# A change to a kernel

A Trainium2 kernel in Tile. Each change is traced through the code before it is run; then its result is given, and at the end why.

## The inputs

From the reference program:

~~~python
kernel_name = 'mk_xattn_ffn_d2_seqx_r4_43a457'
~~~

The reference program's inputs, by name, type and shape:

~~~text
x: float32 [16, 256, 256]
ctx_1024: float32 [16, 256, 256]
L0_xattn_igate_w: float32 [8, 768]
L0_xattn_igate_b: float32 [8]
L0_xattn_fgate_w: float32 [8, 768]
L0_xattn_fgate_b: float32 [8]
L0_xattn_ln_scale: float32 [256]
L0_ffn_gate_w: float32 [16, 256]
L0_ffn_Wg: float32 [16, 512, 256]
L0_ffn_Wu: float32 [16, 512, 256]
L0_ffn_Wd: float32 [16, 256, 512]
L0_ffn_Ws_g: float32 [512, 256]
L0_ffn_Ws_u: float32 [512, 256]
L0_ffn_Ws_d: float32 [256, 512]
L1_ffn_Wg: float32 [256, 8]
L1_ffn_bg: float32 [8]
L1_ffn_W1: float32 [8, 256, 1024]
L1_ffn_b1: float32 [8, 1024]
L1_ffn_W2: float32 [8, 1024, 256]
L1_ffn_b2: float32 [8, 256]
L1_ffn_gamma: float32 [256]
L1_ffn_beta: float32 [256]
~~~

## The kernel

This version passes the check below. Parts that the changes do not touch are left out, as marked.

~~~python
from contextlib import ExitStack
import concourse.bass as bass
import concourse.tile as tile
from concourse import mybir
from concourse.masks import make_identity
from concourse._compat import with_exitstack
F32 = mybir.dt.float32
U32 = mybir.dt.uint32
I32 = mybir.dt.int32
DRAM = bass.MemoryType.DRAM
AF = mybir.ActivationFunctionType
ALU = mybir.AluOpType
AX = mybir.AxisListType
PSUM = bass.MemoryType.PSUM
P = 128
B, S, D = 16, 256, 256
HB = B // 2
NT = B * S // P
NH, DH = 8, 32
E0, F0, CAP = 16, 512, 32
E1, H1 = 8, 1024
LN_EPS = 1e-5
CELL_EPS = 1e-6
BIG = 1e30
TT = 256
NJ = B * S * 2 // TT + E1 - 1
NU = B * S * 2 // TT + E1 // 2
NE = -((E1 * (TT - 1) - B * S) // TT)
RS = B * S
XROWS = E1 * RS + E1 * TT
INIT = 512
XW = D + 2
PK_B1 = 2 * H1 + (H1 // P) * D
PK_B2 = PK_B1 + H1 // P
PK = PK_B2 + D
LOWEST = -3e38
ENGINES = {getattr(mybir.EngineType, e) for e in ("PE", "Activation", "DVE", "SP")}
@with_exitstack
def xattn_ffn_kernel(ctx: ExitStack, tc: tile.TileContext, ins, out: bass.AP):
    nc = tc.nc
    x_d, ctx_d, ctxT_d = ins["x"], ins["ctx"], ins["ctxT"]
    const = ctx.enter_context(tc.tile_pool(name="const", bufs=1))
    stat = ctx.enter_context(tc.tile_pool(name="stat", bufs=2))
    xs = const.tile([P, NT, D], F32, name="xs")
# ... lines 45 to 47 left out
    ident = const.tile([P, P], F32, name="ident")
    make_identity(nc, ident)
    causal = const.tile([P, 3, P], F32, name="causal")
# ... lines 51 to 56 left out
    ones = const.tile([P, S], F32, name="ones")
    nc.vector.memset(ones, 1.0)
    iota_s = const.tile([P, S], F32, name="iota_s")
    nc.gpsimd.iota(iota_s, pattern=[[1, S]], base=0, channel_multiplier=0,
                   allow_small_or_imprecise_dtypes=True)
    iota_p = const.tile([P, 2], F32, name="iota_p")
    nc.gpsimd.iota(iota_p, pattern=[[P, 2]], base=0, channel_multiplier=1,
                   allow_small_or_imprecise_dtypes=True)
    before_m = const.tile([P, P], F32, name="before_m")
# ... lines 66 to 70 left out
    ones_m = const.tile([P, P], F32, name="ones_m")
    nc.vector.memset(ones_m, 1.0)
    idf = const.tile([P, NT], F32, name="idf")
    nc.gpsimd.iota(idf, pattern=[[P, NT]], base=0, channel_multiplier=1,
                   allow_small_or_imprecise_dtypes=True)
    dram = ctx.enter_context(tc.tile_pool(name="dram", bufs=1, space=DRAM))
    xg_d = dram.tile([XROWS, XW], F32, name="xg_d")
    acc_d = dram.tile([B * S + INIT, 2 * D], F32, name="acc_d")
    blank = const.tile([P, INIT // P, XW], F32, name="blank")
# ... lines 80 to 95 left out
    bmask = const.tile([P, HB], F32, name="bmask")
    nc.vector.tensor_reduce(bmask, ident.rearrange("p (b e) -> p b e", e=E0), AX.X, ALU.add)
    jmask = const.tile([P, 4], F32, name="jmask")
    nc.vector.tensor_tensor(jmask, bmask[:, 0:4], bmask[:, 4:8], ALU.add)
    gmask = const.tile([P, 2, E0], F32, name="gmask")
    nc.vector.tensor_reduce(gmask, ident.rearrange("p (n j e) -> p n e j", n=2, j=4), AX.X,
                            ALU.add)
    base = const.tile([P, 2], F32, name="base")
# ... lines 104 to 106 left out
    slot_i = [const.tile([P, 2, E0], U32, name=f"slot_i{k}") for k in range(2)]
    slot_w = [const.tile([P, 2, E0], F32, name=f"slot_w{k}") for k in range(2)]
    rwT = const.tile([P, 2, 32], F32, name="rwT")
    nc.vector.memset(rwT, 0.0)
    nc.sync.dma_start(rwT[:, :, 0:E0], ins["gate_wT"].rearrange("(c p) e -> p c e", p=P))
    wg = const.tile([P, 2, E1], F32, name="wg1")
    bg = const.tile([P, E1], F32, name="bg1")
    nc.sync.dma_start(wg, ins["Wg1"].rearrange("(c p) e -> p c e", p=P))
    nc.sync.dma_start(bg, ins["bg"].partition_broadcast(P))
    gam = const.tile([P, D], F32, name="gam")
    bet = const.tile([P, D], F32, name="bet")
    nc.sync.dma_start(gam, ins["gamma"].partition_broadcast(P))
    nc.sync.dma_start(bet, ins["beta"].partition_broadcast(P))
    start = const.tile([P, E1], F32, name="start")
    nc.vector.tensor_scalar(start, iota_s[:, 0:E1], float(RS), None, ALU.mult)
    def rsqrt_v(var, n, name, pool=None):
        ve = stat.tile([P, n], F32, tag="rv_ve", name=f"{name}_ve", padded_shape=[P, NT])
        nc.vector.tensor_scalar(ve, var, LN_EPS, None, ALU.add)
        hi = stat.tile([P, n], I32, tag="rv_hi", name=f"{name}_hi", padded_shape=[P, NT])
        nc.vector.tensor_scalar(hi, ve.bitcast(I32), 1, None, ALU.logical_shift_right)
        if pool is None:
            r = stat.tile([P, n], F32, tag="rv_r", name=f"{name}_r", padded_shape=[P, NT])
        else:
            r = pool.tile([P, n], F32, tag=f"rv_{name[:2]}", name=f"{name}_r", bufs=4)
        nc.vector.tensor_scalar(r.bitcast(I32), hi, -1.0, float(0x5F3759DF), ALU.mult, ALU.add)
        t = stat.tile([P, n], F32, tag="rv_t", name=f"{name}_t", padded_shape=[P, NT])
# ... lines 133 to 137 left out
    def stats(mv, i, src):
        st = stat.tile([P, 6], F32, tag="bnst", name="bnst", bufs=6)
        nc.vector.bn_stats(st, src)
        nc.vector.bn_aggr(mv[:, i, :], st)
    def new_mv(name):
        return stat.tile([P, NT, 2], F32, tag="mv", name=name)
    def normalize(dst, src, mv, r, i):
        nc.vector.tensor_scalar(dst, src, mv[:, i, 0:1], r[:, i : i + 1], ALU.subtract, ALU.mult)
    mv2 = new_mv("mv2")
    with ExitStack() as ph:
        wide = ph.enter_context(tc.tile_pool(name="a_wide", bufs=1))
        qT = wide.tile([P, 2, B, S], F32, name="qT")
        ctxT = wide.tile([P, 2, B, S], F32, name="ctxT")
        gw = wide.tile([P, 6, 2 * NH], F32, name="gw")
        gw4 = wide.tile([P, 4, 32], F32, name="gw4")
        gb = wide.tile([P, 1], F32, name="gb")
        lnsc = wide.tile([P, D], F32, name="lnsc")
# ... lines 155 to 165 left out
        cneg = wide.tile([P, P], F32, name="cneg")
# ... lines 167 to 171 left out
        bmk = wide.tile([P, 4, DH], F32, name="bmk")
# ... lines 173 to 181 left out
        La = wide.tile([P, B, P], F32, name="La")
        Rm = wide.tile([P, 4, P], F32, name="Rm")
# ... lines 184 to 195 left out
        w1T = wide.tile([P, P], F32, name="w1T")
        nmT = wide.tile([P, 2, P], F32, name="nmT")
        sel = wide.tile([P, 4, 32], F32, name="sel")
# ... lines 199 to 201 left out
        gq = wide.tile([P, P], F32, name="gq")
        with ExitStack() as pg:
            gp = pg.enter_context(tc.tile_pool(name="g_sb", bufs=1))
            qp = pg.enter_context(tc.tile_pool(name="g_q", bufs=3))
            ps_t = pg.enter_context(tc.tile_pool(name="g_pst", bufs=3, space=PSUM))
            ps_g = pg.enter_context(tc.tile_pool(name="g_psg", bufs=1, space=PSUM))
            for k in range(4):
                mv1 = gp.tile([P, 8, 2], F32, tag="mv1", name=f"mv1_{k}", bufs=2)
# ... lines 210 to 212 left out
                nr1 = gp.tile([P, 8], F32, tag="nr1", name=f"nr1_{k}", bufs=2)
                nc.vector.scalar_tensor_tensor(nr1, mv1[:, :, 0], -1.0, r1, ALU.mult, ALU.mult)
                for b in range(4 * k, 4 * k + 4):
                    q = qp.tile([P, 2, D], F32, tag="q", name=f"q_{b}")
# ... lines 217 to 220 left out
                    pt = ps_t.tile([P, 2, S], F32, tag="pt", name=f"pt_{b}")
# ... lines 222 to 228 left out
            gps = ps_g.tile([P, 2, 512], F32, name="gps")
# ... lines 230 to 239 left out
            gs = gp.tile([P, 4, S], F32, name="gs")
            nc.scalar.activation(gs.rearrange("p b s -> p (b s)"),
                                 gps.rearrange("p k c -> p (k c)"), AF.Identity, bias=gb)
            g_d = dram.tile([2, P, S], F32, name="g_d")
# ... lines 244 to 249 left out
            ig = gp.tile([P, S], F32, name="ig")
            fg = gp.tile([P, S], F32, name="fg")
            nc.sync.dma_start(fg, g_d[1])
            nc.sync.dma_start(ig, g_d[0])
            ef = gp.tile([P, S], F32, name="ef")
# ... lines 255 to 257 left out
            lf = gp.tile([P, S], F32, name="lf")
            nc.vector.scalar_tensor_tensor(lf, fg, 0.0, ef, ALU.min, ALU.subtract)
            cs = gp.tile([P, S], F32, name="cs")
            nc.vector.tensor_tensor_scan(cs, ones, lf, 0.0, ALU.mult, ALU.add)
            aa = gp.tile([P, S], F32, name="aa")
            nc.vector.tensor_tensor(aa, ig, cs, ALU.subtract)
            Mx = gp.tile([P, S], F32, name="Mx")
            nc.vector.tensor_tensor_scan(Mx, aa, aa, LOWEST, ALU.max, ALU.max)
            nM = gp.tile([P, S], F32, name="nM")
            nc.vector.tensor_scalar(nM, Mx, -1.0, None, ALU.mult)
            a_d = dram.tile([2, P, S], F32, name="a_d")
# ... lines 269 to 279 left out
            nm = gp.tile([P, S], F32, name="nm")
            nc.vector.tensor_tensor(nm, cs, Mx, ALU.add)
            w1 = gp.tile([P, P], F32, name="w1")
# ... lines 283 to 285 left out
            pw = ps_t.tile([P, 2, S], F32, tag="pt", name="pw1")
# ... lines 287 to 292 left out
        with ExitStack() as pa:
            dp = pa.enter_context(tc.tile_pool(name="at_d", bufs=2))
            cp = pa.enter_context(tc.tile_pool(name="at_c", bufs=3))
            sp = pa.enter_context(tc.tile_pool(name="at_s", bufs=2))
            hp = pa.enter_context(tc.tile_pool(name="at_h", bufs=3))
            np_ = pa.enter_context(tc.tile_pool(name="at_n", bufs=2))
            ps_a = pa.enter_context(tc.tile_pool(name="at_psa", bufs=2, space=PSUM))
            ps_q = pa.enter_context(tc.tile_pool(name="at_psq", bufs=2, space=PSUM))
            ps_m = pa.enter_context(tc.tile_pool(name="at_psm", bufs=2, space=PSUM))
            dts, cts, qks, hts, nss, cks, sts = {}, {}, {}, {}, {}, {}, {}
            zcs = [wide.tile([P, 2, 4, 32], F32, name=f"zc_{k}") for k in range(2)]
            for zc in zcs:
                nc.gpsimd.memset(zc, 0.0)
            def fetch(b):
                ck = cp.tile([P, 2, D], F32, tag="ck", name=f"ck_{b}")
                nc.sync.dma_start(ck, ctx_d[b].rearrange("(t p) d -> p t d", p=P))
                cks[b] = ck
            def state(b):
                ck, pairs = cks[b], slice(b * NH, (b + 1) * NH)
                v1 = sp.tile([P, 2, P + 4], F32, tag="v1", name=f"v1_{b}")
# ... lines 313 to 320 left out
                st = ps_m.tile([P, 2, 256], F32, tag="m", name=f"st_{b}")
# ... lines 322 to 324 left out
                gbc = ps_m.tile([P, 2, 256], F32, tag="m", name=f"gbc_{b}")
# ... lines 326 to 332 left out
                bd = sp.tile([P, 2, P], F32, tag="bd", name=f"bd_{b}")
# ... lines 334 to 344 left out
                qg = sp.tile([P, 2, P], F32, tag="qg", name=f"qg_{b}")
                nc.vector.tensor_tensor(qg, qT[:, :, b, P:S], gbc[:, :, 0:P], ALU.mult)
                sts[b] = bd, zc, qg
            def decay(b, u):
                if u == 0:
                    dts[b] = dp.tile([P, 4, 4, P], F32, tag="dt", name=f"dt_{b}")
                rows = slice(32 * u, 32 * u + 4 + B)
                ar = ps_a.tile([P, 4, P], F32, tag="ar", name=f"ar_{b}_{u}")
# ... lines 353 to 361 left out
            def scores(b):
                for p in range(2):
                    qk = ps_q.tile([P, 2, 4, P], F32, tag="qk", name=f"qk_{b}_{p}")
                    for u in range(4):
                        c, cols = u // 2, slice((u % 2) * P, (u % 2 + 1) * P)
                        for j in range(2):
                            rows = slice(DH * (2 * p + j), DH * (2 * p + j + 1))
                            nc.tensor.matmul(qk[:, j, u, :], ctxT[rows, c, b, cols],
                                             qT[rows, c, b, cols], start=True, stop=True)
                    qks[b, p] = qk
            def weigh(b):
                ct = dp.tile([P, 4, 4, P], F32, tag="ct", name=f"ct_{b}")
                for p in range(2):
                    two = slice(2 * p, 2 * p + 2)
                    nc.vector.scalar_tensor_tensor(
                        ct[:, two].rearrange("p j u s -> p (j u s)"),
                        qks.pop((b, p)).rearrange("p j u s -> p (j u s)"), DH ** -0.5,
                        dts[b][:, two].rearrange("p j u s -> p (j u s)"), ALU.mult, ALU.mult,
                    )
                cts[b] = ct
            def values(b):
                ct, ck = cts.pop(b), cks.pop(b)
                bd, zc, qg = sts.pop(b)
                hT = ps_m.tile([P, 2, S], F32, tag="m", name=f"hT_{b}")
                for c in range(2):
                    for th in range(2):
                        cols = slice(th * P, (th + 1) * P)
                        if th:
                            for j in range(4):
                                rows = slice(DH * j, DH * (j + 1))
                                nc.tensor.matmul(hT[rows, c, cols], bd[:, c, rows], qg[:, c, :],
                                                 start=True, stop=False)
                        for j in range(4):
                            rows = slice(DH * j, DH * (j + 1))
                            nc.tensor.matmul(
                                hT[rows, c, cols],
                                ck[:, th, c * P + DH * j : c * P + DH * (j + 1)],
                                ct[:, j, 2 * c + th, :], start=(th == 0), stop=True,
                            )
                hs = hp.tile([P, 2, S], F32, tag="hs", name=f"hs_{b}")
                nc.scalar.copy(hs, hT)
                hts[b] = hs
                ns = ps_m.tile([P, P], F32, tag="m", name=f"ns_{b}", padded_shape=[P, 512])
                for i in range(6):
                    for j in range(4):
                        rows = slice(DH * j, DH * (j + 1))
                        if i < 4:
                            lhs, rhs = sel[:, i, :], ct[:, j, i, :]
                        else:
                            lhs, rhs = zc[:, i - 4, j, :], qg[:, i - 4, :]
                        nc.tensor.matmul(ns[rows, :], lhs, rhs, start=(i == 0), stop=(i == 5))
                nb = hp.tile([P, P], F32, tag="nb", name=f"nb_{b}")
                nc.scalar.copy(nb, ns)
                nss[b] = nb
            hhs = {}
            def finish(b):
                g = b // 4
                pt = ps_m.tile([P, 2, 2, P], F32, tag="m", name=f"ht_{b}")
# ... lines 420 to 423 left out
                pd = ps_m.tile([P, 4, 32], F32, tag="m", name=f"pd_{b}", padded_shape=[P, 16, 32])
                nc.tensor.transpose(pd.rearrange("p j i -> p (j i)"), nss.pop(b), ident)
                sums = pd[:, :, 0:4].rearrange("p j (c t) -> p t c j", c=2)
                nmb = nmT[:, :, b * NH : (b + 1) * NH].rearrange("p t (c j) -> p t c j", c=2)
                den = np_.tile([P, 2, 2, 4], F32, tag="den", name=f"den_{b}")
                for th in range(2):
                    nc.vector.tensor_tensor(den[:, th], sums[:, th], nmb[:, th], ALU.max)
                    nc.vector.scalar_tensor_tensor(den[:, th], sums[:, th], -1.0, den[:, th],
                                                   ALU.mult, ALU.max)
                nc.vector.tensor_scalar(den, den, CELL_EPS, None, ALU.add)
                nc.vector.reciprocal(den, den)
                if b % 4 == 0:
                    hhs[g] = (np_.tile([P, 8, D], F32, tag="hh", name=f"hh_{g}"),
                              np_.tile([P, 8, 2], F32, tag="mvh", name=f"mvh_{g}"))
                hh, mvh = hhs[g]
                i = 2 * (b % 4)
                nc.vector.tensor_tensor(
                    hh[:, i : i + 2, :].rearrange("p t (h e) -> p t h e", e=DH),
                    pt.rearrange("p t c (j e) -> p t (c j) e", e=DH),
                    den.rearrange("p t c j -> p t (c j)").unsqueeze(3).to_broadcast([P, 2, NH, DH]),
                    ALU.mult,
                )
# ... lines 446 to 450 left out
                nrh = np_.tile([P, 8], F32, tag="nrh", name=f"nrh_{g}")
                nc.vector.scalar_tensor_tensor(nrh, mvh[:, :, 0], -1.0, rh, ALU.mult, ALU.mult)
                for bb in range(4):
# ... lines 454 to 458 left out
                    nc.gpsimd.tensor_tensor(
                        hh[:, two, :], hh[:, two, :], lnsc.unsqueeze(1).to_broadcast([P, 2, D]),
                        ALU.mult,
                    )
# ... lines 463 to 490 left out
    h2_d = [dram.tile([HB * S, D], F32, name=f"h2_d{k}") for k in range(2)]
    x2_d = [dram.tile([HB * S, D], F32, name=f"x2_d{k}") for k in range(2)]
    acc_v = acc_d[0 : B * S, :].rearrange("(n p) (c d) -> p n c d", p=P, c=2)
    work = ctx.enter_context(ExitStack())
    work.enter_context(tc.manual_schedule(engines=ENGINES))
    keep = work.enter_context(tc.tile_pool(name="keep", bufs=1, reuse_waits="tile"))
    big = work.enter_context(tc.tile_pool(name="big", bufs=3, reuse_waits="tile"))
    wp = work.enter_context(tc.tile_pool(name="e_w", bufs=2, reuse_waits="tile"))
    xp = work.enter_context(tc.tile_pool(name="e_x", bufs=3, reuse_waits="tile"))
    hid = work.enter_context(tc.tile_pool(name="e_hid", bufs=2, reuse_waits="tile"))
    cp = work.enter_context(tc.tile_pool(name="l_ctx", bufs=3, reuse_waits="tile"))
    qp = work.enter_context(tc.tile_pool(name="l_q", bufs=4, reuse_waits="tile"))
    tp = work.enter_context(tc.tile_pool(name="t_tmp", bufs=2, reuse_waits="tile"))
    sg = work.enter_context(tc.tile_pool(name="t_stage", bufs=6, reuse_waits="tile"))
    ps_t = work.enter_context(tc.tile_pool(name="pst", bufs=1, space=PSUM, reuse_waits="tile"))
    ps_m = work.enter_context(tc.tile_pool(name="psm", bufs=3, space=PSUM, reuse_waits="tile"))
    ps_o = work.enter_context(tc.tile_pool(name="pso", bufs=2, space=PSUM, reuse_waits="tile"))
    ps_a = work.enter_context(tc.tile_pool(name="psa", bufs=2, space=PSUM, reuse_waits="tile"))
    now, later = [0], {}
    front = []
    def in_turn(*group):
        for i in group:
            for before in front:
                tc.add_manual_dep(
                    i.ins, before.ins.name,
                    mybir.DependencyInfo(mybir.DependencyClass.NoSync,
                                         mybir.DependencyReason.DATA),
                    reason="the written order",
                )
        front[:] = group
    def after(n, fn, *args):
        later.setdefault(now[0] + n, []).append((fn, args))
    def steps(n, fns, *args):
        for f in fns:
            m, f = f if isinstance(f, tuple) else (1, f)
            after(n, f, *args)
            n += m
    def piece():
        now[0] += 1
        for fn, args in later.pop(now[0], []):
            fn(*args)
    def new_h2T(k):
        t = big.tile([P, PK], F32, tag="big", name=f"h2T_{k}")
        return t[:, 0 : 4096].rearrange("p (g c k t) -> p g c k t", g=4, c=2, k=4)
    h2Ts = [new_h2T(0)]
    ws = big.tile([P, PK], F32, tag="big", name="ws")
    wsg = ws[:, 0:1024].rearrange("p (c f) -> p c f", f=F0)
    wsu = ws[:, 1024:2048].rearrange("p (c f) -> p c f", f=F0)
    wsd = ws[:, 2048:3072].rearrange("p (c d) -> p c d", d=D)
    nc.sync.dma_start(wsg, ins["Ws_gT"].rearrange("(c p) f -> p c f", p=P))
    nc.sync.dma_start(wsu, ins["Ws_uT"].rearrange("(c p) f -> p c f", p=P))
    nc.sync.dma_start(wsd, ins["Ws_dT"].rearrange("(c p) d -> p c d", p=P))
    h2Ts.append(new_h2T(1))
    def scaled(mv, name, pool=None):
        n = mv.shape[1]
        r = rsqrt_v(mv[:, :, 1], n, name, pool or tp)
        nr = (pool or tp).tile([P, n], F32, tag=f"n{name[:2]}", name=f"n{name}", bufs=4)
        nc.vector.scalar_tensor_tensor(nr, mv[:, :, 0], -1.0, r, ALU.mult, ALU.mult)
        return r, nr
    r2s, h2s, lgs = {}, {}, {}
    def enter_1(g):
        if g % 2 == 0:
            r2s[g // 2] = scaled(mv2[:, 4 * g : 4 * g + 8, :], f"r2_{g // 2}", keep)
        r, nr = r2s[g // 2]
        h2s[g] = h2 = sg.tile([P, 4, D], F32, tag="st", name=f"h2_{g}")
        for k in range(4):
            i = 4 * g + k
            nc.scalar.activation(h2[:, k, :], xs[:, i, :], AF.Identity,
                                 bias=nr[:, i % 8 : i % 8 + 1], scale=r[:, i % 8 : i % 8 + 1])
    def enter_2(g):
        h2 = h2s.pop(g)
        nc.sync.dma_start(
            h2_d[g // 4][(g % 4) * 512 : (g % 4 + 1) * 512, :]
            .rearrange("(k p) d -> p k d", p=P), h2,
        )
        for c in range(2):
            pt = ps_a.tile([P, 4, P], F32, tag="pa", name=f"h2t_{g}_{c}")
            for k in range(4):
                nc.tensor.transpose(pt[:, k, :], h2[:, k, c * P : (c + 1) * P], ident)
            if c == 0:
                nc.scalar.copy(h2Ts[g // 4][:, g % 4, c], pt)
            else:
                nc.vector.tensor_copy(h2Ts[g // 4][:, g % 4, c], pt)
    def logits(g):
        if g % 4 == 0:
            lgs[g // 4] = ps_t.tile([P, 512], F32, tag="pt", name=f"lg_{g // 4}")
# ... lines 577 to 581 left out
        if j == 3:
            hb = g // 4
            lgT = tp.tile([P, 4, P], F32, tag="nT", name=f"lgT_{hb}")
            nc.vector.tensor_copy(lgT.rearrange("p k t -> p (k t)"), lgs.pop(hb))
            ch = {"lgT": lgT}
            steps(1, [choose_1, choose_2, (2, choose_3)] + [choose_top] * (CAP // 8)
                  + [choose_4, (2, choose_5), choose_6], hb, ch)
    def choose_1(hb, ch):
        pl = ps_a.tile([P, 2, 2, 4, 32], F32, tag="pa", name=f"lt_{hb}")
        for k in range(4):
            nc.tensor.transpose(pl[:, k // 2, k % 2].rearrange("p j e -> p (j e)"),
                                ch["lgT"][:, k, :], ident)
        lg = pl.rearrange("p b t j e -> p (b t) j e")[:, :, :, 0:E0]
        lmax = tp.tile([P, 4, 4], F32, tag="lmax", name=f"lmax_{hb}", bufs=1)
        nc.vector.tensor_reduce(lmax, lg, AX.X, ALU.max)
        ex = qp.tile([P, 4, 4, E0], F32, tag="q3", name=f"ex_{hb}", padded_shape=[P, 8, 4, E0])
        nc.vector.tensor_tensor(
            ex, lg, lmax.unsqueeze(3).to_broadcast([P, 4, 4, E0]), ALU.subtract
        )
        ch["ex"] = ex
    def choose_2(hb, ch):
        exr = ch["ex"].rearrange("p k j e -> p (k j e)")
        nc.scalar.activation(exr, exr, AF.Exp)
    def choose_3(hb, ch):
        ex = ch["ex"]
        lsum = tp.tile([P, 4, 4], F32, tag="lsum", name=f"lsum_{hb}", bufs=1)
        nc.vector.tensor_reduce(lsum, ex, AX.X, ALU.add)
        nc.vector.reciprocal(lsum, lsum)
        scr = qp.tile([P, 2, 4, 2, E0], F32, tag="q3", name=f"scr_{hb}",
                      padded_shape=[P, 4, 4, 2, E0])
        for k in range(4):
            nc.vector.tensor_tensor(
                scr[:, k % 2, :, k // 2, :], ex[:, k],
                lsum[:, k].unsqueeze(2).to_broadcast([P, 4, E0]), ALU.mult,
            )
        ch.update(scr=scr, r=0)
    def choose_top(hb, ch):
        def fresh(name):
            return qp.tile([P, S], F32, tag="q3", name=name, padded_shape=[P, 2 * S])
        r, o = ch["r"], slice(8 * ch["r"], 8 * ch["r"] + 8)
        ch["r"] += 1
        if r == 0:
            ps = ps_a.tile([P, 2, P], F32, tag="pa", name=f"scT_{hb}", padded_shape=[P, 4, P])
# ... lines 625 to 629 left out
            ch["w"] = tp.tile([P, CAP], F32, tag="topw", name=f"topw_{hb}", bufs=1)
            ch["iu"] = tp.tile([P, CAP], U32, tag="topu", name=f"topu_{hb}", bufs=1)
        w, iu, left = ch["w"], ch["iu"], ch["left"]
        nc.vector.max(w[:, o], left)
        nc.vector.max_index(iu[:, o], w[:, o], left)
        if r < CAP // 8 - 1:
            ch["left"] = fresh(f"left_{hb}_{r}")
            nc.vector.match_replace(ch["left"], w[:, o], left, -1.0)
    def choose_4(hb, ch):
        ix = tp.tile([P, CAP], F32, tag="topi", name=f"topi_{hb}", bufs=1)
        nc.vector.tensor_copy(ix, ch["iu"])
        by = qp.tile([P, 2, 4, CAP], F32, tag="q3", name=f"by_j_{hb}", padded_shape=[P, 4, 4, CAP])
        for k, src in enumerate((ix, ch["w"])):
            nc.vector.tensor_tensor(
                by[:, k], src.unsqueeze(1).to_broadcast([P, 4, CAP]),
                jmask.unsqueeze(2).to_broadcast([P, 4, CAP]), ALU.mult,
            )
        ch["by"] = by
    def choose_5(hb, ch):
        ch["pq"] = pq = ps_a.tile([P, 2, 2, E0], F32, tag="pa", name=f"slot_{hb}",
                                  padded_shape=[P, 16, 2, E0])
        for k in range(2):
            nc.tensor.matmul(pq[:, k].rearrange("p n e -> p (n e)"),
                             ch["by"][:, k].rearrange("p j c -> p (j c)"),
                             gmask.rearrange("p n e -> p (n e)"), start=True, stop=True)
        at = tp.tile([P, 2, E0], F32, tag="at", name=f"at_{hb}", bufs=1)
        nc.vector.tensor_tensor(at, pq[:, 0], base.unsqueeze(2).to_broadcast([P, 2, E0]),
                                ALU.add)
        nc.vector.tensor_copy(slot_i[hb], at)
        nc.vector.tensor_copy(slot_w[hb], pq[:, 1])
    def choose_6(hb, ch):
        for n in range(2):
            fetch_x(16 * hb + n)
    def shared(g):
        four = slice(4 * g, 4 * g + 4)
        h2T = h2Ts[g // 4][:, g % 4]
        ht = hid.tile([P, F0 // P, 512], F32, tag="ht", name=f"ht_s{g}")
        for f in range(F0 // P):
            fs = slice(f * P, (f + 1) * P)
            gp = ps_m.tile([P, 512], F32, tag="mm", name=f"g_s{g}_{f}")
            up = ps_m.tile([P, 512], F32, tag="mm", name=f"u_s{g}_{f}")
# ... lines 671 to 674 left out
            ge = hid.tile([P, 512], F32, tag="ge", name=f"ge_s{g}_{f}")
# ... lines 676 to 678 left out
        for n in range(0, 4, 2):
            o = ps_o.tile([P, 2, D], F32, tag="o", name=f"so_{g}_{n}")
# ... lines 681 to 693 left out
    def fetch_x0(k, hb, e):
        x = xp.tile([P, 2, D], F32, tag="x", name=f"x_{hb}_{e}", padded_shape=[P, 2, XW])
        in_turn(*[
            nc.gpsimd.indirect_dma_start(
                out=x[:, n, :], out_offset=None, in_=h2_d[hb][:, :],
                in_offset=bass.IndirectOffsetOnAxis(ap=slot_i[hb][:, n, e : e + 1], axis=0),
            ) for n in range(2)
        ])
        xrows[k] = x
    def fetch_gu(k, hb, e):
        wgu = wp.tile([P, 4, F0], F32, tag="wgu", name=f"wgu_{hb}_{e}")
        nc.sync.dma_start(wgu, ins["WguT"][e].rearrange("p (k f) -> p k f", f=F0))
        wts[k] = [wgu]
    def fetch_d(k, hb, e):
        wd = wp.tile([P, F0 // P, D], F32, tag="wd", name=f"wd_{hb}_{e}")
        nc.sync.dma_start(wd, ins["WdT"][e].rearrange("(c p) d -> p c d", p=P))
        wts[k].append(wd)
        if hb == 0:
            blank_rows(e, E0)
    def turn(k):
        x = xrows.pop(k)
        pt = ps_t.tile([P, 2, 2, P], F32, tag="pt", name=f"xt_{k}")
        for c in range(2):
            for n in range(2):
                nc.tensor.transpose(pt[:, c, n, :], x[:, n, c * P : (c + 1) * P], ident)
        xTs[k] = xT = xp.tile([P, 2, TT], F32, tag="xT", name=f"xT_{k}", bufs=2)
        nc.vector.tensor_copy(xT, pt.rearrange("p c n t -> p c (n t)"))
        if k >= 2 * E0:
            j = k - 2 * E0
            xw = tp.tile([P, 2], F32, tag="xw", name=f"xw_{j}", bufs=4)
            nc.vector.tensor_copy(xw, x[:, :, D])
            idu = tp.tile([P, 2], U32, tag="idu", name=f"idu_{j}", bufs=NE + 8)
            nc.vector.tensor_copy(idu, x[:, :, D + 1])
            row = tp.tile([P, 2], U32, tag="row", name=f"row_{j}", bufs=6)
            nc.vector.tensor_scalar(row, x[:, :, D + 1], 2.0, None, ALU.mult)
            xws[j] = xw
            idus[j], rows_of[j] = idu, row
    def up0(k, hb, e):
        w, xT = wts[k][0], xTs.pop(k)
        ht = hid.tile([P, F0 // P, 512], F32, tag="ht", name=f"ht_{hb}_{e}")
        for f in range(F0 // P):
            fs = slice(f * P, (f + 1) * P)
            gu = ps_m.tile([P, 2, TT], F32, tag="mm", name=f"gu_{hb}_{e}_{f}")
# ... lines 737 to 740 left out
            ge = hid.tile([P, 512], F32, tag="ge", name=f"ge_{hb}_{e}_{f}")
# ... lines 742 to 746 left out
    def down0(k, ht, hb, e):
        w = wts.pop(k)[1]
        o = ps_o.tile([P, 2, D], F32, tag="o", name=f"eo_{hb}_{e}")
        for n in range(2):
# ... lines 751 to 753 left out
        res = xp.tile([P, 2, D], F32, tag="res", name=f"res_{hb}_{e}", bufs=2)
        for n in range(2):
            nc.scalar.activation(res[:, n, :], o[:, n, :], AF.Copy,
                                 scale=slot_w[hb][:, n, e : e + 1])
        put_rows(res, x2_d[hb][:, :], slot_i[hb][:, :, e : e + 1], compute_op=ALU.add)
        piece()
    def put_rows(res, to, rows, **how):
        pair = []
        for n in range(res.shape[1]):
            put = nc.gpsimd.indirect_dma_start(
                out=to, out_offset=bass.IndirectOffsetOnAxis(ap=rows[:, n], axis=0),
                in_=res[:, n, :], in_offset=None, **how,
            )
            for other in pair:
                tc.declare_no_dep(put.ins, other.ins, reason="rows of distinct tokens")
            pair.append(put)
        in_turn(*pair)
    run = start
    early_loads, late_rows = [], []
    def fetch_1(p, at):
        nc.sync.dma_start(
            xs[:, 4 * p : 4 * p + 4, :],
            x2_d[p // 4][(p % 4) * 512 : (p % 4 + 1) * 512, :].rearrange("(k q) d -> q k d", q=P),
        )
        at["kT"] = []
        for b in (2 * p, 2 * p + 1):
            kT = cp.tile([P, 2, S], F32, tag="kT", name=f"kT_{b}", bufs=2)
            nc.sync.dma_start(kT, ctxT_d[b].rearrange("(c p) s -> p c s", p=P))
            at["kT"].append(kT)
    def stats_of(p, at, name):
        at["mv"] = mv = tp.tile([P, 4, 2], F32, tag=name, name=f"{name}_{p}")
        for k in range(4):
            stats(mv, k, xs[:, 4 * p + k, :])
    def attend_1(p, at):
        stats_of(p, at, "mv3")
    def attend_2(p, at):
        at["r"] = scaled(at["mv"], f"r3_{p}")
    def normalized(p, at, outs):
        r, nr = at["r"]
        for k in range(4):
            nc.scalar.activation(outs[k], xs[:, 4 * p + k, :], AF.Identity,
                                 bias=nr[:, k : k + 1], scale=r[:, k : k + 1])
    def attend_3(p, at):
        at["q"] = [qp.tile([P, 2, D], F32, tag="q3", name=f"q3_{2 * p + m}") for m in range(2)]
        normalized(p, at, [at["q"][k // 2][:, k % 2, :] for k in range(4)])
        at["sm"] = []
        for b in (2 * p, 2 * p + 1):
            kT = at["kT"][b % 2]
            kk = ps_a.tile([P, 4, P], F32, tag="pa", name=f"kk_{b}")
# ... lines 803 to 809 left out
            sm = cp.tile([P, 3, P], F32, tag="sm", name=f"sm_{b}")
            nc.vector.tensor_tensor(sm, kk[:, 0:3, :], causal, ALU.mult)
            at["sm"].append(sm)
    def attend_4(p, at):
        for m in range(2):
            sm, q = at["sm"][m], at["q"][m]
            pp = ps_a.tile([P, 2, D], F32, tag="pa", name=f"pp_{2 * p + m}")
            nc.tensor.matmul(pp[:, 0, :], sm[:, 0, :], q[:, 0, :], start=True, stop=True)
            nc.tensor.matmul(pp[:, 1, :], sm[:, 1, :], q[:, 0, :], start=True, stop=False)
            nc.tensor.matmul(pp[:, 1, :], sm[:, 2, :], q[:, 1, :], start=False, stop=True)
            nc.vector.tensor_tensor(q, q, pp, ALU.add)
            two = slice(4 * p + 2 * m, 4 * p + 2 * m + 2)
            nc.vector.tensor_tensor(xs[:, two, :], xs[:, two, :], q, ALU.add)
    def attend_5(p, at):
        stats_of(p, at, "mv4")
    def attend_6(p, at):
        at["r"] = scaled(at["mv"], f"r4_{p}")
    def attend_7(p, at):
        at["st"] = sts = [sg.tile([P, 2, 2, XW], F32, tag="st", name=f"st_{2 * p + m}")
                          for m in range(2)]
        normalized(p, at, [sts[k // 2][:, k % 2, 0, 0:D] for k in range(4)])
        for m in range(2):
            two = slice(4 * p + 2 * m, 4 * p + 2 * m + 2)
            in_turn(nc.gpsimd.tensor_copy(sts[m][:, :, :, D + 1],
                                          idf[:, two].unsqueeze(2).to_broadcast([P, 2, 2])))
            in_turn(nc.gpsimd.tensor_copy(sts[m][:, :, 1, 0:D], sts[m][:, :, 0, 0:D]))
            nc.vector.tensor_tensor(xs[:, two, :], xs[:, two, :],
                                    bet.unsqueeze(1).to_broadcast([P, 2, D]), ALU.add)
    def attend_8(p, at):
        sts = at["st"]
        at["nT"] = []
        for m in range(2):
            b = 2 * p + m
            nc.sync.dma_start(acc_v[:, 2 * b : 2 * b + 2, 0, :], sts[m][:, :, 0, 0:D])
            pt = ps_a.tile([P, 2, 2, P], F32, tag="pa", name=f"nt_{b}")
# ... lines 845 to 849 left out
            nT = tp.tile([P, 2, 2, P], F32, tag="nT", name=f"nT_{b}")
# ... lines 851 to 854 left out
    def attend_9(p, at):
        lps = ps_a.tile([P, 4, E1], F32, tag="pa", name=f"lps_{p}", padded_shape=[P, 64, E1])
# ... lines 857 to 860 left out
        lg = tp.tile([P, 4, E1], F32, tag="lg", name=f"lg1_{p}")
        nc.vector.tensor_tensor(lg, lps, bg.unsqueeze(1).to_broadcast([P, 4, E1]), ALU.add)
        top = tp.tile([P, 4, 8], F32, tag="top", name=f"top_{p}")
        tiu = tp.tile([P, 4, 8], U32, tag="tiu", name=f"tiu_{p}")
        for k in range(4):
            nc.vector.max(top[:, k, :], lg[:, k, :])
            nc.vector.max_index(tiu[:, k, :], top[:, k, :], lg[:, k, :])
        at["df"] = df = tp.tile([P, 4], F32, tag="df", name=f"df_{p}")
        nc.vector.tensor_tensor(df, top[:, :, 0], top[:, :, 1], ALU.subtract)
        at["tiu"] = tiu
    def attend_10(p, at):
        df = at["df"]
        nc.scalar.activation(df, df, AF.Tanh, scale=0.5)
        tif = tp.tile([P, 4, 2], F32, tag="tif", name=f"tif_{p}")
        nc.vector.tensor_copy(tif, at["tiu"][:, :, 0:2])
        at["oh"] = oh = tp.tile([P, 4, 2, E1], F32, tag="oh", name=f"oh_{p}")
        nc.vector.tensor_tensor(
            oh, iota_s[:, 0:E1].unsqueeze(1).unsqueeze(1).to_broadcast([P, 4, 2, E1]),
            tif.unsqueeze(3).to_broadcast([P, 4, 2, E1]), ALU.is_equal,
        )
        at["ms"] = ms = tp.tile([P, 9, E1], F32, tag="ms", name=f"ms_{p}")
# ... lines 882 to 889 left out
    def attend_11(p, at):
        nonlocal run
        oh, ms, sts = at["oh"], at["ms"], at["st"]
        rk = ps_a.tile([P, 5, E1], F32, tag="pa", name=f"rk_{p}", padded_shape=[P, 64, E1])
# ... lines 894 to 897 left out
        pos = tp.tile([P, 4, E1], F32, tag="pos", name=f"pos_{p}")
        nc.vector.tensor_tensor(pos, rk[:, 0:4], run.unsqueeze(1).to_broadcast([P, 4, E1]),
                                ALU.add)
        nxt = tp.tile([P, E1], F32, tag="run", name=f"run_{p}")
        nc.vector.tensor_tensor(nxt, rk[:, 4], run, ALU.add)
        run = nxt
        nc.vector.tensor_tensor(oh, oh, pos.unsqueeze(2).to_broadcast([P, 4, 2, E1]), ALU.mult)
        slot = tp.tile([P, 4, 2], F32, tag="slot", name=f"slot1_{p}")
        nc.vector.tensor_reduce(slot, oh, AX.X, ALU.add)
        slu = tp.tile([P, 4, 2], U32, tag="slu", name=f"slu_{p}", bufs=3)
        nc.vector.tensor_copy(slu, slot)
        puts = []
        for k in range(4):
            for n in range(2):
                put = nc.gpsimd.indirect_dma_start(
                    out=xg_d[:, :],
                    out_offset=bass.IndirectOffsetOnAxis(ap=slu[:, k, n : n + 1], axis=0),
                    in_=sts[k // 2][:, k % 2, n, :], in_offset=None,
                )
                puts.append(put)
                tc.declare_no_dep(put.ins, group="rows", reason="rows of distinct tokens")
                tc.add_to_no_dep_group("rows", put.ins)
                if p >= 4:
                    late_rows.append(put.ins)
                    for load in early_loads:
                        tc.declare_no_dep(put.ins, load, reason="rows of the other half")
        in_turn(*puts)
        if p % 4 == 3:
            table(p // 4)
    ATTEND = [(2, fetch_1), attend_1, attend_2, attend_3, attend_4, attend_5, attend_6, attend_7,
              attend_8, attend_9, attend_10, attend_11]
    total = keep.tile([P, 1], I32, name="total")
    tabs = [keep.tile([P, 2, n], I32, name=f"tab{n}") for n in (NE, NJ - NE)]
    known = [0]
    cnt = keep.tile([P, E1], F32, name="cnt")
    done = keep.tile([P, E1 + 1], F32, name="done")
    def table(half):
        whole, n, to = half == 0, (NE, NJ - NE)[half], tabs[half]
        nc.vector.tensor_tensor(cnt, run, start, ALU.subtract)
        full = tp.tile([P, RS // TT], F32, name=f"full{half}", bufs=1)
        nc.vector.tensor_scalar(full, iota_s[:, 0 : RS // TT], float(TT),
                                float(TT - 1) if whole else None, ALU.mult,
                                ALU.add if whole else ALU.bypass)
        cmp = tp.tile([P, E1, RS // TT], F32, tag="cmp", name=f"cmp{half}", bufs=1)
        nc.vector.tensor_tensor(
            cmp, cnt.unsqueeze(2).to_broadcast([P, E1, RS // TT]),
            full.unsqueeze(1).to_broadcast([P, E1, RS // TT]), ALU.is_gt,
        )
        tiles = tp.tile([P, E1], F32, name=f"tiles{half}", bufs=1)
        nc.vector.tensor_reduce(tiles, cmp, AX.X, ALU.add)
        step = tiles
        if not whole:
            nc.vector.tensor_tensor(tiles, tiles, done[:, 0:E1], ALU.subtract)
            step = tp.tile([P, E1], F32, name="step", bufs=1)
            nc.vector.tensor_tensor(step, tiles, done[:, 0:E1], ALU.add)
            nc.vector.tensor_tensor(step, step, done[:, 1 : E1 + 1], ALU.subtract)
        upto = tp.tile([P, E1], F32, name=f"upto{half}", bufs=1)
        nc.vector.tensor_tensor_scan(upto, ones[:, 0:E1], tiles, 0.0, ALU.mult, ALU.add)
        if not whole:
            nc.vector.tensor_copy(total, upto[:, E1 - 1 : E1])
        behind = tp.tile([P, n, E1], F32, tag="behind", name=f"behind{half}", bufs=1,
                         padded_shape=[P, NJ - NE, E1])
        nc.vector.tensor_tensor(
            behind, upto.unsqueeze(1).to_broadcast([P, n, E1]),
            iota_s[:, 0:n].unsqueeze(2).to_broadcast([P, n, E1]), ALU.is_le,
        )
        eid = tp.tile([P, n], F32, name=f"eid{half}", bufs=1)
        nc.vector.tensor_reduce(eid, behind, AX.X, ALU.add)
        nc.vector.tensor_tensor(
            behind, behind, step.unsqueeze(1).to_broadcast([P, n, E1]), ALU.mult
        )
        first = tp.tile([P, n], F32, name=f"first{half}", bufs=1)
        nc.vector.tensor_reduce(first, behind, AX.X, ALU.add)
        nc.vector.tensor_tensor(first, iota_s[:, 0:n], first, ALU.subtract)
        if not whole:
            nc.vector.tensor_scalar(first, first, done[:, 0:1], None, ALU.add)
        nc.vector.tensor_scalar(first, first, float(TT), None, ALU.mult)
        nc.vector.scalar_tensor_tensor(to[:, 1, :], eid, float(RS), first, ALU.mult, ALU.add)
        nc.vector.tensor_scalar(to[:, 0, :], eid, float(E1 - 1), None, ALU.min)
        known[0] += n
        flush()
        if whole:
            nc.vector.memset(done, 0.0)
            nc.vector.tensor_tensor(done[:, 0:E1], tiles, upto, ALU.subtract)
            nc.vector.tensor_scalar(done[:, 0:E1], done[:, 0:E1], float(NE), 0.0, ALU.add, ALU.max)
            nc.vector.tensor_tensor(done[:, 0:E1], done[:, 0:E1], tiles, ALU.min)
    xws, idus, rows_of, sums_of, early = {}, {}, {}, {}, []
    def at_table(j, i, engine, most):
        tab, n = (tabs[0], j) if j < NE else (tabs[1], j - NE)
        return nc.values_load(
            tab[0:1, i, n : n + 1], engines=(engine,), min_val=0, max_val=most,
            skip_runtime_bounds_check_because="a minimum with the last expert, or a sum of "
                                              "whole tiles, made it",
        )
    def fetch_x1(k, j):
        r = at_table(j, 1, mybir.EngineType.SP, XROWS - TT)
        x = xp.tile([P, 2, XW], F32, tag="x", name=f"x_{j}")
        load = nc.sync.dma_start(x, xg_d[bass.ds(r, TT), :].rearrange("(h p) c -> p h c", p=P))
        if j < NE:
            early_loads.append(load.ins)
            for put in late_rows:
                tc.declare_no_dep(load.ins, put, reason="rows of the other half")
        xrows[k] = x
    def fetch_w1(k, j):
        e = at_table(j, 0, mybir.EngineType.SP, E1 - 1)
        wts[k] = w = big.tile([P, PK], F32, tag="big", name=f"w_{j}")
        rows = bass.ds(e * P, P)
        cuts = (0, H1, 2 * H1, 3 * H1, PK)
        for i in range(4):
            part = slice(cuts[i], cuts[i + 1])
            load = (nc.sync.dma_start, w[:, part], ins["experts"][rows, part])
            if i and j < NU:
                after(i, *load)
            else:
                load[0](*load[1:])
    def up1(k, j):
        w, xT = wts[k], xTs.pop(k)
        ht = hid.tile([P, H1 // P, TT], F32, tag="ht", name=f"h_{j}")
        for i in range(H1 // P):
            u = ps_m.tile([P, TT], F32, tag="mm", name=f"u_{j}_{i}", padded_shape=[P, 512])
# ... lines 1018 to 1024 left out
                piece()
        return ht
    def last(j):
        return NU - 2 <= j < NU
    def down1(k, ht, j):
        w, xw = wts.pop(k), xws.pop(j)
        yo = xp.tile([P, 2, D], F32, tag="res", name=f"yo_{j}", bufs=2)
        b2 = w[:, PK_B2:PK]
        for h in range(2):
            if not (h and y.shape[1] == 2):
                y = ps_o.tile([P, 1 if last(j) else 2, D], F32, tag="o", name=f"y_{j}_{h}",
                              padded_shape=[P, 2, D])
            for i in range(H1 // P):
                nc.tensor.matmul(
                    y[:, h % y.shape[1], :], ht[:, i, h * P : (h + 1) * P],
                    w[:, 2 * H1 + i * D : 2 * H1 + (i + 1) * D],
                    start=(i == 0), stop=(i == H1 // P - 1),
                )
            if not h and j != NU - 2:
                piece()
            if last(j):
                nc.vector.tensor_tensor(yo[:, h], y[:, 0], b2, ALU.add)
                nc.vector.scalar_tensor_tensor(
                    sums_of[j][:, h, 0, :], yo[:, h, :], xw[:, h : h + 1],
                    sums_of[j][:, h, 0, :], ALU.mult, ALU.add,
                )
                if j < NU - 1:
                    put_rows(sums_of[j][:, h : h + 1, 0, :], sum_rows(j),
                             rows_of[j][:, h : h + 1].unsqueeze(2))
                if not h and j == NU - 2:
                    piece()
        if not last(j):
            nc.vector.tensor_tensor(yo, y, b2.unsqueeze(1).to_broadcast([P, 2, D]), ALU.add)
            for h in range(2):
                nc.vector.tensor_scalar(yo[:, h, :], yo[:, h, :], xw[:, h : h + 1], None, ALU.mult)
            put_rows(yo, sum_rows(j), rows_of[j].unsqueeze(2), compute_op=ALU.add)
            if j < NE:
                early.append(j)
            elif j < NU:
                finish_behind(j, FINISH[max(j - NU + 6, 0)])
            if j == NU - 3:
                after(2, finish_1, NU - 2)
        else:
            if j < NU - 1:
                finish_1(j + 1)
                steps(2, [(0, finish_2), (0, finish_3), finish_4], j)
            else:
                finish_2(j)
                finish_3(j)
                finish_4(j)
        piece()
    def sum_rows(j):
        return (acc_d[0 : HB * S, :] if j < NE else acc_d).rearrange("r (c d) -> (r c) d", c=2)
    def finish_1(j):
        sums = sg.tile([P, 2, 2, D], F32, tag="st", name=f"sums_{j}")
        in_turn(*[
            nc.gpsimd.indirect_dma_start(
                out=sums[:, h].rearrange("p c d -> p (c d)"), out_offset=None, in_=acc_d[:, :],
                in_offset=bass.IndirectOffsetOnAxis(ap=idus[j][:, h : h + 1], axis=0),
            ) for h in range(2)
        ])
        sums_of[j] = sums
    def finish_2(j):
        sums = sums_of[j]
        mv = tp.tile([P, 2, 2], F32, tag="mv5", name=f"mv5_{j}")
        for h in range(2):
            stats(mv, h, sums[:, h, 0, :])
        r5s[j] = scaled(mv, f"r5_{j}")
    def finish_3(j):
        sums = sums_of[j]
        r, nr = r5s.pop(j)
        for h in range(2):
            nc.scalar.activation(sums[:, h, 0, :], sums[:, h, 0, :], AF.Identity,
                                 bias=nr[:, h : h + 1], scale=r[:, h : h + 1])
    def finish_4(j):
        sums = sums_of.pop(j)
        nc.vector.tensor_tensor(sums[:, :, 0, :], sums[:, :, 0, :],
                                gam.unsqueeze(1).to_broadcast([P, 2, D]), ALU.mult)
        nc.vector.tensor_tensor(sums[:, :, 0, :], sums[:, :, 0, :], sums[:, :, 1, :], ALU.add)
        put_rows(sums[:, :, 0, :], out[:, :], idus[j].unsqueeze(2), bounds_check=B * S - 1,
                 oob_is_err=False)
    r5s = {}
    FINISH = ((2, 9, 11, 13), (2, 7, 9, 10), (2, 5, 7, 8), (1, 3, 4, 5))
    FINISH_EARLY = (2, 10, 11, 15)
    def finish_behind(j, behind):
        for n, step in zip(behind, (finish_1, finish_2, finish_3, finish_4)):
            after(n, step, j)
    jobs = [(0, hb, e) for hb in range(2) for e in range(E0)] + [(1, j) for j in range(NU)]
    pending, due = None, []
    def fetch(k, how):
        if k >= len(jobs):
            return
        if jobs[k][0] and jobs[k][1] >= known[0]:
            due.append((k, how))
        else:
            how[jobs[k][0]](k, *jobs[k][1:])
    def flush():
        for k, how in due[:]:
            if jobs[k][1] < known[0]:
                due.remove((k, how))
                after(2 if how[1] is fetch_x1 else 1, fetch, k, how)
    def fetch_x(k):
        fetch(k, (fetch_x0, fetch_x1))
    def fetch_w(k):
        fetch(k, (fetch_gu, fetch_w1))
    def end_job():
        nonlocal pending
        if pending is not None:
            k, ht = pending
            (down0, down1)[jobs[k][0]](k, ht, *jobs[k][1:])
        pending = None
    def job(k):
        nonlocal pending
        kind, args = jobs[k][0], jobs[k][1:]
        if k + 2 not in (E0, E0 + 1):
            fetch_x(k + 2)
        if k in xrows:
            turn(k)
        if k + 1 < len(jobs):
            later.setdefault(now[0] + 2, []).insert(0, (turn, (k + 1,)))
        ht = (up0, up1)[kind](k, *args)
        if k + 2 < 2 * E0:
            fetch_w(k + 2)
        end_job()
        if k + 1 < 2 * E0:
            fetch_d(k + 1, *jobs[k + 1][1:])
        if k + 2 >= 2 * E0:
            fetch_w(k + 2)
        pending = k, ht
# ... lines 1154 to 1170 left out
    fetch_d(0, *jobs[0][1:])
    for k in range(E0):
        job(k)
    for g in range(4, 8):
        shared(g)
        if g == 4:
            end_job()
            for p in range(4):
                steps(3 + 12 * p, ATTEND, p, {})
    for k in range(E0, 2 * E0):
        job(k)
    for p in range(4):
        steps((4, 8, 13, 18)[p], ATTEND, p + 4, {})
    for k in range(2 * E0, len(jobs)):
        if k > 2 * E0 + NE + 2 and k % 2 and early:
            finish_behind(early.pop(0), FINISH_EARLY)
        job(k)
    end_job()
    assert not later and not early and not due
    more = nc.values_load(
        total[0:1, 0:1], min_val=0, max_val=NJ - NE,
        skip_runtime_bounds_check_because="the sum of at most NJ - NE tiles",
    )
    with tc.If(more > NU - NE):
        for j in range(NU, NJ):
            k = 2 * E0 + j
            fetch_x1(k, j)
            fetch_w1(k, j)
# ... lines 1199 to 1202 left out
def kernel(**inputs):
# ... lines 1204 to 1208 left out
    arrays = {
# ... lines 1210 to 1216 left out
        "WguT": np.stack([a["L0_ffn_Wg"], a["L0_ffn_Wu"]], 1).transpose(0, 3, 1, 2)
        .reshape(E0, 2, P, 2, F0).transpose(0, 2, 3, 1, 4).reshape(E0, P, 4 * F0),
        "WdT": a["L0_ffn_Wd"].transpose(0, 2, 1),
        "Ws_gT": a["L0_ffn_Ws_g"].T,
# ... lines 1221 to 1224 left out
        "experts": np.concatenate([
            a[L1 + "W1"].reshape(E1, 2, P, H1).transpose(0, 2, 1, 3).reshape(E1, P, 2 * H1),
            a[L1 + "W2"].reshape(E1, H1 // P, P, D).transpose(0, 2, 1, 3).reshape(E1, P, -1),
            a[L1 + "b1"].reshape(E1, H1 // P, P).transpose(0, 2, 1),
            np.broadcast_to(a[L1 + "b2"][:, None, :], (E1, P, D)),
        ], 2).reshape(E1 * P, PK),
        "gamma": a[L1 + "gamma"],
        "beta": a[L1 + "beta"],
    }
    nc = bacc.Bacc("TRN2", target_bir_lowering=False, num_devices=1)
    feed, ins = {}, {}
    for name, v in arrays.items():
        v = np.ascontiguousarray(v)
        feed[f"in_{name}"] = v
        ins[name] = nc.dram_tensor(f"in_{name}", v.shape, mybir.dt.from_np(v.dtype),
                                   kind="ExternalInput").ap()
    out = nc.dram_tensor("out", (B * S, D), F32, kind="ExternalOutput").ap()
    with tile.TileContext(nc) as tc:
        xattn_ffn_kernel(tc, ins, out)
    r = run_bass_kernel_spmd(nc, [feed], core_ids=[0])
    return r.results[0]["out"].reshape(B, S, D)
~~~

## The check

Each version is built for the chip and then run in the instruction-level simulator with its race detector on. The run must end, and the outputs must be finite and agree with the reference within bounds. A version can fail by a data race, a semaphore race, a deadlock, NaN or inf, wrong values, a read of memory that it has not written, or a refusal by the build. The simulator fills memory that was never written with NaN and refuses most reads of bytes that still belong to an earlier tile. Tile gives a tile its slot at its first write; tiles of one tag take their slots in the order in which the code first writes them, while other ready work may be reordered; a deadlock over slots is found when the kernel is built.

## Change 1, to the kernel above

~~~diff
--- before.py
+++ after.py
@@ -757,13 +757,15 @@
                                  scale=slot_w[hb][:, n, e : e + 1])
         put_rows(res, x2_d[hb][:, :], slot_i[hb][:, :, e : e + 1], compute_op=ALU.add)
         piece()
-    def put_rows(res, to, rows, **how):
+    def put_rows(res, to, rows, beside=None, **how):
         pair = []
         for n in range(res.shape[1]):
             put = nc.gpsimd.indirect_dma_start(
                 out=to, out_offset=bass.IndirectOffsetOnAxis(ap=rows[:, n], axis=0),
                 in_=res[:, n, :], in_offset=None, **how,
             )
+            if beside:
+                tc.declare_no_dep(put.ins, group=beside, reason="gathered again")
             for other in pair:
                 tc.declare_no_dep(put.ins, other.ins, reason="rows of distinct tokens")
             pair.append(put)
@@ -1057,7 +1059,7 @@
             nc.vector.tensor_tensor(yo, y, b2.unsqueeze(1).to_broadcast([P, 2, D]), ALU.add)
             for h in range(2):
                 nc.vector.tensor_scalar(yo[:, h, :], yo[:, h, :], xw[:, h : h + 1], None, ALU.mult)
-            put_rows(yo, sum_rows(j), rows_of[j].unsqueeze(2), compute_op=ALU.add)
+            put_rows(yo, sum_rows(j), rows_of[j].unsqueeze(2), "gathers", compute_op=ALU.add)
             if j < NE:
                 early.append(j)
             elif j < NU:
@@ -1077,12 +1079,15 @@
         return (acc_d[0 : HB * S, :] if j < NE else acc_d).rearrange("r (c d) -> (r c) d", c=2)
     def finish_1(j):
         sums = sg.tile([P, 2, 2, D], F32, tag="st", name=f"sums_{j}")
-        in_turn(*[
+        both = [
             nc.gpsimd.indirect_dma_start(
                 out=sums[:, h].rearrange("p c d -> p (c d)"), out_offset=None, in_=acc_d[:, :],
                 in_offset=bass.IndirectOffsetOnAxis(ap=idus[j][:, h : h + 1], axis=0),
             ) for h in range(2)
-        ])
+        ]
+        in_turn(*both)
+        for i in both:
+            tc.add_to_no_dep_group("gathers", i.ins)
         sums_of[j] = sums
     def finish_2(j):
         sums = sums_of[j]
~~~

### Trace

1. The hunks, in order.
 - `put_rows(res, to, rows, beside=None, **how)`: new fourth positional parameter. The down0, finish_4 and `last(j)` calls printed pass only three positionals plus keywords, so `beside` stays None there.
 - Inside the loop, `if beside: tc.declare_no_dep(put.ins, group=beside, ...)`: drops the dependency between the scatter and the members of the named group.
 - down1, branch `not last(j)`: the accumulating scatter into `acc_d` now passes "gathers".
 - finish_1: both gathers from `acc_d` into `sums` (tag "st") are kept in a list, put in turn, then added to group "gathers". No shape, slot, bank or index changes.

2. Call binding. `put_rows(yo, sum_rows(j), rows_of[j].unsqueeze(2), "gathers", compute_op=ALU.add)` binds `beside="gathers"` and leaves `how={'compute_op': ...}`. The string does not reach `indirect_dma_start`. finish_4 passes `bounds_check` and `oob_is_err` as keywords, which still land in `how`. The signature closes.

3. Does the first scatter name a group that is empty? Job 0 of layer 1 scatters long before any finish_1. In attend_11, `tc.declare_no_dep(put.ins, group="rows", ...)` comes before `tc.add_to_no_dep_group("rows", put.ins)`, so the first put there already names an empty group. No refusal follows from this.

4. Which dependencies go? The gather reads `acc_d[:, :]`, and the scatter reads and adds into `acc_d` viewed as `(r c) d` with row `2*id`. Before the change a scatter written after a gather had to wait for it (write after read). A gather written after a scatter waits for it (read after write). Is the second wait also lost? The gathers only join the group and declare nothing. For loads against late rows the kernel writes the declaration on both sides: `tc.declare_no_dep(put.ins, load, ...)` in attend_11 and `tc.declare_no_dep(load.ins, put, ...)` in fetch_x1. That suggests a declaration acts for the instruction that makes it, against earlier ones. On that reading, gather j still waits for scatter j. The builder's exact treatment is not printed.

5. Constants: NE = -((8*255-4096)//256) = 9, NJ = 39, NU = 36. Jobs 0 to 8 come from the first half's full tiles and go to `early`. Jobs 9 to 33 call `finish_behind` with `FINISH[max(j-30, 0)]`, whose first entry is 2, or 1 from j = 33. Jobs 34 and 35 are `last`.

6. Middle trip, j = 20. Scatter 20 is issued, then `after(2, finish_1, 20)`. The closing `piece()` is +1, and the next is in up1 of a later job, where gather 20 is issued. Then comes down1(21) with its scatter. The number of pieces in up1 is partly left out, but `FINISH[0]` puts finish_2 at +9. The only printed readers of `sums_20` that wait for the gather are finish_2 and those after it. A scatter issued between +2 and +9 has no Vector instruction in front of its `yo` that has waited for gather 20.

7. Does the Pool queue order them? `in_turn` adds only `DependencyClass.NoSync` edges: issue order. The Trainium skill's DMA page says nothing orders DMAs across the 16 engines, and that the ordering an author has is the completion semaphore. The row gathered and the row added by two different DMAs can run on different engines. So the removed dependency was the wait.

8. Other waits that could carry the order: scatter j+1 waits for `yo` (DVE), for `rows_of` (DVE), and for the earlier scatter on the same rows. Scatter j+1 after scatter j says nothing of gather j, which follows scatter j. The slot of `res` (bufs=2) waits for scatter j-1, not for a gather. Slot reuse of "st" (bufs=6) waits for much older tiles. None closes it.

9. Do the rows really meet? Each token gives two rows, `oh` of [P, 4, 2, E1], to two experts. Both carry the same id in `sts[...][D+1]`, and so both accumulate at row `2*id`. For adjacent tiles of one expert the tokens are distinct. At an expert boundary where the next expert has no tile among jobs 0 to 8, the last tile holds late tokens and the next tile early ones, so a meeting there is rare.

10. The early gathers are a stronger case. For k-32 = 13, 15, ... 29, `finish_behind(early.pop(0), FINISH_EARLY)` issues the gather of an early job at +2 and its finish_2 at +10. The down1 within job(k) issues the scatter of job 12, 14, ... 28 in that window. The early tiles hold first-half tokens of low experts. The jobs between 12 and 28 include tiles of higher experts that start at their first tokens. With 256 rows each from overlapping ranges of tokens and top-2 routing, shared ids are to be expected for some pair. The stated reason "gathered again" admits the overlap, unlike "rows of distinct tokens" elsewhere.

11. Would values be wrong? A gather that meets such a scatter reads a partial sum. The token's later job gathers again after its own scatter. For job 28 against early 8, the early output scatter is due at +15, and job 28's finish_4 at its own scatter plus 13, later. The output scatters keep their dependencies on `out` and their turn. The final value is therefore sound, and neither NaN nor wrong values follows.

12. Last trips. For j = 34, `after(2, finish_1, NU-2)` gathers after scatter 33, which depends on step 4's direction. The scatter of `sums_of[34]` passes no `beside`, so it keeps its waits against gathers. Job 35's gather, `finish_1(j + 1)` in down1(34), comes after it and waits by its own read. The `tc.If` lines are partly left out; jobs 36 to 38 scatter with the same group.

13. Slots and deadlock: no tile, tag or first write moves, and a dependency is only removed. No cycle can arise from that.

14. Weighing. The value argument holds, but the race detector judges ordering, not whether a later gather repairs a torn row. The earlier declarations concern rows that are really disjoint, so their passing does not show that a declared overlap is excused. The uncertain points are whether the detector honours the declaration or counts the single Pool queue as order for a read before a later write. The forecast is an unordered gather and accumulating scatter on shared rows of `acc_d`, most likely from an early job's gather.

Verdict before the run: it fails with a data race (chance of passing: 42 in 100).

### Result

The version failed with a data race.

~~~text
RaceCondition: Single-core race (core 0)
WRITE(acc_d_95) without proper synchronization with prior op READ(acc_d_95) that updates DMASW2_49 to 528, but this WRITE only waited on DMASW2_49 >= 512. Both are SDMA packets (numbered per (queue, engine) ring, over the whole run, in the order their producers registered them): prior is packet #258 on SWDGE queue 0 (qPoolDynamic) engine 0; current is packet #263 on SWDGE queue 0 (qPoolDynamic) engine 6: different SDMA engines of one queue, and nothing but a waited semaphore orders packets across engines. Remedy: wait the earlier DMA's semaphore before issuing the later one, or keep every pack [cut]
Prior Instruction I-9777 :  PL DMACopy wait:S[DMASW2_49]>=512 out=[dt.float32@sums_16_9774_set:[[1024, 128], [1, 512]]] in=[dt.float32@acc_d_95_set:[[512, 4608], [1, 512]], dt.uint32@idu_16_9347_set:[[2, 128], [1, 1]], R[Pool_last_index_9775]] queue=qPoolDynamic mode=Copy oob_is_err=True cce_op=AluOpType.bypass single_packet=False ant_dge_precooked=False  update:S[DMASW2_49]+=16
Current Instruction I-9849 :  PL DMACopy wait:S[DVE_49]>=1881 out=[dt.float32@acc_d_95_set:[[256, 9216], [1, 256]]] in=[dt.float32@yo_17_9814_set+256:[[512, 128], [1, 256]], dt.uint32@row_17_9511_set+1:[[2, 128], [1, 1]], R[Pool_last_index_9847]] queue=qPoolDynamic mode=Copy oob_is_err=True cce_op=AluOpType.add single_packet=False ant_dge_precooked=False  update:S[DMASW7_49]+=16
~~~

## Why change 1 failed

Another version passed the same check. Against the failing version (the hunks that bear on the fault; 3 others are left out):

~~~diff
--- before.py
+++ after.py
@@ -757,15 +757,13 @@
                                  scale=slot_w[hb][:, n, e : e + 1])
         put_rows(res, x2_d[hb][:, :], slot_i[hb][:, :, e : e + 1], compute_op=ALU.add)
         piece()
-    def put_rows(res, to, rows, beside=None, **how):
+    def put_rows(res, to, rows, **how):
         pair = []
         for n in range(res.shape[1]):
             put = nc.gpsimd.indirect_dma_start(
                 out=to, out_offset=bass.IndirectOffsetOnAxis(ap=rows[:, n], axis=0),
                 in_=res[:, n, :], in_offset=None, **how,
             )
-            if beside:
-                tc.declare_no_dep(put.ins, group=beside, reason="gathered again")
             for other in pair:
                 tc.declare_no_dep(put.ins, other.ins, reason="rows of distinct tokens")
             pair.append(put)
@@ -1059,11 +1057,13 @@
             nc.vector.tensor_tensor(yo, y, b2.unsqueeze(1).to_broadcast([P, 2, D]), ALU.add)
             for h in range(2):
                 nc.vector.tensor_scalar(yo[:, h, :], yo[:, h, :], xw[:, h : h + 1], None, ALU.mult)
-            put_rows(yo, sum_rows(j), rows_of[j].unsqueeze(2), "gathers", compute_op=ALU.add)
+            put_rows(yo, sum_rows(j), rows_of[j].unsqueeze(2), compute_op=ALU.add)
             if j < NE:
                 early.append(j)
-            elif j < NU:
-                finish_behind(j, FINISH[max(j - NU + 6, 0)])
+            elif j == NU - 3:
+                finish_behind(j, (1, 3, 4, 5))
+            elif j < NU and (j - NE) % 2:
+                finish_pair(j)
             if j == NU - 3:
                 after(2, finish_1, NU - 2)
         else:
@@ -1079,15 +1079,12 @@
         return (acc_d[0 : HB * S, :] if j < NE else acc_d).rearrange("r (c d) -> (r c) d", c=2)
     def finish_1(j):
         sums = sg.tile([P, 2, 2, D], F32, tag="st", name=f"sums_{j}")
-        both = [
+        in_turn(*[
             nc.gpsimd.indirect_dma_start(
                 out=sums[:, h].rearrange("p c d -> p (c d)"), out_offset=None, in_=acc_d[:, :],
                 in_offset=bass.IndirectOffsetOnAxis(ap=idus[j][:, h : h + 1], axis=0),
             ) for h in range(2)
-        ]
-        in_turn(*both)
-        for i in both:
-            tc.add_to_no_dep_group("gathers", i.ins)
+        ])
         sums_of[j] = sums
     def finish_2(j):
         sums = sums_of[j]
~~~

The checker's message decides it: `nothing but a waited semaphore orders packets across engines`. `finish_1(16)` gathers `acc_d` into `sums_16` in I-9777, raising `DMASW2_49` from 512 to 528. That gather is scheduled by `finish_behind` at +2 and was issued before job 17's scatter. I-9849, the `h = 1` scatter of `yo_17`, adds into `acc_d`, carries only `DVE_49>=1881`, and is credited with `DMASW2_49 >= 512`, one DMA short. The packets sit on engines 0 and 6.

The missing wait is the write-after-read one that `tc.declare_no_dep(put.ins, group=beside, ...)` drops against members added by `tc.add_to_no_dep_group("gathers", i.ins)`. `in_turn` supplies NoSync order only. Both printed access patterns cover all of `acc_d` (9216 rows of 256, 4608 of 512).

The unchanged kernel kept Tile's wait. The repair removes the declaration, the "gathers" argument and the group membership, which is a cure. Its pairing of gathers probably serves to meet that wait less often (not run).

The DMA skill page agrees that engines are unordered, so a chip could gather a half-updated row. By the code a token in the later scatter is gathered again after it, so lasting harm is not settled; not run.

The trace in hindsight. Steps 4 and 7 decided it: the declaration removes the write-after-read wait, and `in_turn` gives only issue order. Step 6 describes the reported pattern, a middle job's gather followed by the next job's scatter, with 20 and 21 in place of 16 and 17.

Step 14 is false in "most likely from an early job's gather": the reported gather is job 16, outside jobs 0 to 8, scheduled through `FINISH[0]`.

The result settles the doubts of step 14: neither the declaration nor the single queue excuses the pair. It also bears out step 3, as the build accepted the group. Steps 4 and 6 leaned on builder behaviour and on unprinted `up1` lines. Step 11's claim of sound values stays not run.

To carry over. When a change declares no dependency between an accumulating indirect scatter and a gather of the same DRAM tensor whose rows can meet on different engines, look for another wait or an explicit drain that covers the gather before the scatter; NoSync order on the Pool queue is neither, and a later repeat gather does not satisfy the race check.
